# A change to a kernel

A Trainium2 kernel in Tile for eight cores. Each change is traced through the code before it is run; then its result is given, and at the end why.

## The inputs

From the reference program:

~~~python
kernel_name = 'mk_adaln_d1_jaxref_r2_bbaf8e'
~~~

The reference program's inputs, by name, type and shape, before any split over the cores:

~~~text
L0_attn_x: bfloat16 [4, 4096, 512]
L0_attn_w_in: bfloat16 [1024, 512]
L0_attn_b_in: bfloat16 [1024]
L0_attn_w_dt: bfloat16 [512, 512]
L0_attn_b_dt: bfloat16 [512]
L0_attn_A_log: bfloat16 [512, 16]
L0_attn_w_B: bfloat16 [16, 512]
L0_attn_b_B: bfloat16 [16]
L0_attn_w_C: bfloat16 [16, 512]
L0_attn_b_C: bfloat16 [16]
L0_attn_D: bfloat16 [512]
L0_attn_w_out: bfloat16 [512, 512]
L0_attn_b_out: bfloat16 [512]
L0_attn_gamma: bfloat16 [512]
L0_attn_beta: bfloat16 [512]
L0_ffn_Win: bfloat16 [512, 64]
L0_ffn_bin_: bfloat16 [64]
L0_ffn_W1: bfloat16 [64, 16]
L0_ffn_b1: bfloat16 [64, 16]
L0_ffn_W2: bfloat16 [64, 16]
L0_ffn_b2: bfloat16 [64]
L0_ffn_Wout: bfloat16 [64, 512]
L0_ffn_bout: bfloat16 [512]
L0_c: bfloat16 [4, 512]
L0_wmod: bfloat16 [512, 3072]
~~~

## The kernel

This version passes the check below. Parts that the changes do not touch are left out, as marked.

~~~python
import concourse.bass as bass
import concourse.tile as tile
from concourse import mybir
from concourse.libnrt import (
    PhysicalAddress,
    get_dma_mask_from_physical,
    logical_to_physical_core_id,
)
from contextlib import ExitStack
BF = mybir.dt.bfloat16
F32 = mybir.dt.float32
ALU = mybir.AluOpType
AF = mybir.ActivationFunctionType
PSUM = bass.MemoryType.PSUM
POOL = mybir.EngineType.Pool
SP = mybir.EngineType.SP
NOSYNC = mybir.DependencyInfo(mybir.DependencyClass.NoSync, mybir.DependencyReason.DATA)
P = 128
D = 512
KT = 4
N = 16
CH = [512, 1024, 1024, 1024, 512]
BASE = [sum(CH[:i]) for i in range(len(CH))]
# ... lines 24 to 29 stand in the diff
    ab = ("core_a", "core_b")
    return {
        "L0_attn_x": (ab, None, None),
        "L0_c": (ab, None),
# ... lines 34 to 42 left out
def kernel(tc, ins, outs):
# ... lines 44 to 47 left out
    es = ExitStack()
    with es:
        cpool = es.enter_context(tc.tile_pool(name="const", bufs=1))
        gath = [nc.dram_tensor(f"gath{c}", [8, CH[c] // 256, P, D], BF) for c in range(NCH)]
        cdram = [nc.dram_tensor(f"cdram{c}", [N, CH[c]], BF) for c in range(NCH)]
        def const(shape, dt, name):
            return cpool.tile(shape, dt, name=name)
        ident = const([P, P], BF, "ident")
        masks = {g_: const([P, P // g_, 8], BF, f"mask{g_}") for g_ in (1, 2)}
        wT = const([P, KT, 800], BF, "wT")
        woT = const([P, KT, D], BF, "woT")
        bX = const([P, 2], F32, "bX")
        bZ = const([P, 2], F32, "bZ")
        bDT = const([P, 2], F32, "bDT")
        bBC = const([32, 1], F32, "bBC")
        negA = const([P, 2, N], F32, "negA")
        diagD = const([P, 2, P], BF, "diagD")
        modT = const([P, 24], F32, "modT")
        ca1 = const([P, 4], F32, "ca1")
# ... lines 67 to 70 left out
        nmean = const([P, D], BF, "nmean")
# ... lines 72 to 76 left out
        W2b = const([P, 8, 64], BF, "W2b")
        b1c = const([P, 8], F32, "b1c")
        b2c = const([64, 1], F32, "b2c")
        wox = const([65, D], BF, "wox")
        cs = const([P, 4], BF, "cs")
        gts = [const([65, TM // 2], BF, f"gt{i}") for i in range(2)]
        yT = [const([P, 4, CH[c] // 2], BF, f"yT{c}") for c in range(NCH)]
        hTs = [const([P, KT * TM], BF, f"hT{i}") for i in range(2)]
        carry = [const([P, N], F32, f"carry{db}") for db in range(2)]
        hT = [hTs[c % 2][:, 0 : KT * CH[c]].rearrange("p (h k t) -> p h k t", h=2, k=KT) for c in range(NCH)]
        def hcols(c, k, h):
            return hT[c][:, h, k, :] if CH[c] > 512 else hT[c][:, :, k, :]
        xpool = es.enter_context(tc.tile_pool(name="xp", bufs=3))
        lnp = es.enter_context(tc.tile_pool(name="lnp", bufs=1))
        p4 = es.enter_context(tc.tile_pool(name="p4", bufs=4))
        mm = es.enter_context(tc.tile_pool(name="mm", bufs=2, space=PSUM))
        bps = es.enter_context(tc.tile_pool(name="bps", bufs=2, space=PSUM))
        yps = es.enter_context(tc.tile_pool(name="yps", bufs=1, space=PSUM))
        def mmt(shape, dt=F32):
            return mm.tile(shape, dt, name="mm")
        x0 = xpool.tile([P, 4, D], BF, name="x")
        nc.sync.dma_start(out=x0[:], in_=x[0, 0:512, :].rearrange("(i p) d -> p i d", p=P))
        ST = {c: {} for c in range(NCH)}
        nc.gpsimd.memset(nhalf[:], -0.5)
        def ln_stats(c, xt, nt):
            st = ST[c]
            sm = p4.tile([P, 4], F32, name="sm")
            ss = p4.tile([P, 4], F32, name="ss")
            xn = lnp.tile([P, 4, D], BF, name="xn")
            nb = p4.tile([P, 4], F32, name="nb")
            me = p4.tile([P, 4], F32, name="me")
            rs = p4.tile([P, 4], F32, name="rs")
            junk = lnp.tile([P, D], BF, name="junk")
            work = []
            def a(i):
                def f():
                    nc.scalar.activation(junk[:], xt[:, i, :], AF.Identity, accum_out=sm[:, i : i + 1])
                return f
            def b():
                nc.gpsimd.tensor_scalar(nb[:, 0:nt], sm[:, 0:nt], -SQ / 512.0, None, ALU.mult)
                nc.gpsimd.tensor_scalar(me[:, 0:nt], sm[:, 0:nt], 1.0 / 512.0, None, ALU.mult)
            def s(i):
                def f():
                    nc.scalar.activation(junk[:], xt[:, i, :], AF.Square, bias=nb[:, i : i + 1], scale=SQ, accum_out=ss[:, i : i + 1])
                return f
            def r():
                nc.gpsimd.tensor_scalar(ss[:, 0:nt], ss[:, 0:nt], EPS, None, ALU.add)
                nc.gpsimd.tensor_tensor(rs[:, 0:nt], ss[:, 0:nt], nhalf[:, 0:nt], ALU.pow)
            def n(i):
                def f():
                    nc.vector.tensor_scalar(xn[:, i, :], xt[:, i, :], me[:, i : i + 1], rs[:, i : i + 1], ALU.subtract, ALU.mult)
                return f
            work += [a(i) for i in range(nt)] + [b] + [s(i) for i in range(nt)] + [r] + [n(i) for i in range(nt)]
            st["xn"] = xn
            return work
        pid = nc.sync.partition_id()
        half = nc.sync.snap(pid % 2)
        with tc.tile_pool(name="setup", bufs=1) as sp:
# ... lines 135 to 205 left out
                    nc.tensor.transpose(pt[:, i * P : (i + 1) * P], ST[0]["xn"][:, i, k * P : (k + 1) * P], ident[:])
# ... lines 207 to 224 left out
            nc.vector.tensor_scalar(negA[:], negA[:], -1.0, None, ALU.mult)
            Df = stile([P, 2], F32, "Df")
            nc.vector.tensor_copy(Df[:], Db[:])
            for db in range(2):
                nc.vector.tensor_scalar(diagD[:, db, :], ident[:], Df[:, db : db + 1], None, ALU.mult)
        mk = lambda name, bufs: es.enter_context(tc.tile_pool(name=name, bufs=bufs, reuse_waits="tile"))
# ... lines 231 to 238 stand in the diff
                shared_outs=[t[:] for t in yT] + [t[:] for t in hTs] + [t[:, :, :, :] for t in gath],
                sems=3 * NCH,
            )
        )
        def late_setup(lp):
            def lt(shape, dt, name):
                return lp.tile(shape, dt, name=name)
# ... lines 246 to 248 left out
            wm = {}
            sm = {}
            def c0():
                nc.gpsimd.memset(onesf[:], 1.0)
                nc.gpsimd.memset(nmean[:], -1.0 / 512.0)
                nc.gpsimd.memset(mcol[:], 1.0 / 512.0)
                nc.gpsimd.tensor_copy(iof[:], ident[:])
                nc.gpsimd.memset(e0[:], 0.0)
# ... lines 257 to 263 stand in the diff
            def ldm(i):
                wm[i] = lt([P, KT, D], BF, "wm")
                nc.sync.dma_start(out=wm[i][:], in_=g["wmod"][:, i * D : (i + 1) * D].rearrange("(t p) d -> p t d", p=P))
            def loads():
                ldm(2)
                small("gam", [P, 4], g["a_gamma"][:].rearrange("(t p) -> p t", p=P))
                small("bet", [P, 4], g["a_beta"][:].rearrange("(t p) -> p t", p=P))
                small("wo", [P, KT, D], g["a_w_out"][:, :].rearrange("(t p) d -> p t d", p=P))
                small("boutB", [P, D], g["a_b_out"][:].partition_broadcast(P))
                small("win", [P, KT, 64], g["f_Win"][:, :].rearrange("(t p) m -> p t m", p=P))
                small("w1", [64, N], g["f_W1"][:, :])
                small("w2", [64, N], g["f_W2"][:, :])
                small("b1b", [P, 8], g["f_b1"][:, :].flatten().rearrange("(g p) -> p g", p=P))
                small("b2b", [64, 1], g["f_b2"][:].unsqueeze(1))
                small("binb", [64, 1], g["f_bin_"][:].unsqueeze(1))
# ... lines 279 to 290 stand in the diff
                m = lt([P, 4], F32, "clm")
                nc.vector.tensor_scalar(s[:], src, 0.0, 2.0, ALU.is_ge, ALU.mult)
                nc.vector.scalar_tensor_tensor(m[:], src, -1.0, src, ALU.mult, ALU.max)
                nc.vector.tensor_scalar(m[:], m[:], 0.25, None, ALU.max)
                nc.vector.scalar_tensor_tensor(dst, s[:], -1.0, m[:], ALU.add, ALU.mult)
# ... lines 296 to 302 left out
            def wo_tr(k):
                def f():
                    pt = mmt([P, D], BF)
                    for t in range(4):
                        nc.tensor.transpose(pt[:, t * P : (t + 1) * P], sm["wo"][:, t, k * P : (k + 1) * P], ident[:])
                    mu = lt([P, 1], F32, "mu")
                    jk = lt([P, D], BF, "jk")
# ... lines 310 to 324 stand in the diff
                gg = lt([P, 4], F32, "gg")
                nc.vector.tensor_tensor(gg[:], gac[:], sm["gam"][:], ALU.mult)
# ... lines 327 to 336 stand in the diff
                pt = rows(gbc)
                woxf = lt([65, D], F32, "woxf")
                nc.vector.tensor_tensor(woxf[:], sm["woxr"][:], pt[0:65, :], ALU.mult)
# ... lines 340 to 346 stand in the diff
                sbb = lt([P, 4], BF, "sbb")
                nc.vector.tensor_copy(sbb[:], modT[:, 12:16])
                wf = lt([P, KT, 64], F32, "wf")
                for k in range(KT):
                    nc.vector.tensor_scalar(wf[:, k, :], sm["win"][:, k, :], cb1[:, k : k + 1], None, ALU.mult)
# ... lines 352 to 354 left out
                nc.vector.tensor_tensor(sbias[:], pt[:], sm["binb"][:], ALU.add)
                pt = mmt([P, 64])
                for k in range(KT):
                    nc.tensor.matmul(pt[:], onesf[:], wf[:, k, :], start=(k == 0), stop=(k == KT - 1))
                wm_ = lt([P, 64], F32, "wmean")
# ... lines 360 to 366 stand in the diff
                nc.gpsimd.tensor_tensor(E1[:].rearrange("m g (a i) -> m (g a) i", i=N), m64, sm["w1"][:].unsqueeze(1).to_broadcast([64, 64, N]), ALU.mult)
                nc.gpsimd.tensor_tensor(E2[:].rearrange("m g (a i) -> m (g a) i", i=N), m64, sm["w2"][:].unsqueeze(1).to_broadcast([64, 64, N]), ALU.mult)
                pt = mmt([P, 8, 64], BF)
                for q in range(8):
                    nc.tensor.transpose(pt[:, q, :], E2[:, q, :], ident[0:64, 0:64])
# ... lines 372 to 385 stand in the diff
                me = lg % 8
                base = lg - me
                node = arm.node_id_4
                def target(r):
                    ph = logical_to_physical_core_id(base + r, node, trn_type="TRN2")
                    pa = PhysicalAddress.from_phys(ph, node_id=node)
                    m = get_dma_mask_from_physical(int(arm) % 128, ph)
                    return dict(pid=pa.pnc, routing_id=arm.pa.rid, dma_engine_mask=_pick(m, ENG))
                yield me, target
        def load_own(c):
            nt = CH[c] // 256
            t = xpool.tile([P, 4, D], BF, name="x")
            nc.sync.dma_start(
# ... lines 399 to 584 stand in the diff
                        st["yG"] = pc.tile([P, 4, D], BF, name="yG")
# ... lines 586 to 616 stand in the diff
                        st["x1T"] = pc.tile([P, KT, TM // 2], BF, name="x1T")
# ... lines 618 to 631 stand in the diff
                        nc.tensor.matmul(pt[:, i, 0:65], st["x1T"][:, k, i * P : (i + 1) * P], winc[:, k, :], start=(k == 0), stop=(k == KT - 1))
                    for k in range(KT):
                        nc.tensor.matmul(pt[:, i, 65:66], st["sq"][:, k, i * P : (i + 1) * P], mcol[:], start=(k == 0), stop=(k == KT - 1))
                s = pc.tile([P, 4, 64], BF, name="s0")
                mv = p4.tile([P, 4, 2], F32, name="mv")
                nc.vector.tensor_copy(mv[:, 0:nt], pt[:, 0:nt, 64:66])
                nc.vector.tensor_copy(s[:, 0:nt], pt[:, 0:nt, 0:64])
                rs = p4.tile([P, 4], F32, name="rs2")
                nc.gpsimd.tensor_tensor(rs[:, 0:nt], mv[:, 0:nt, 0], mv[:, 0:nt, 0], ALU.mult)
# ... lines 641 to 681 stand in the diff
                    cc.remote_dma(gath[c][me, :, :, :].rearrange("i p d -> p i d"), st["o"][:, 0:nt, :], remote_sem=sem, **target(0))
                    if me == 0:
                        cc.wait_inc(sem, 8 * ENG, acquire=[gath[c][:, :, :, :]])
                        nc.sync.dma_start(
# ... lines 686 to 727 stand in the diff
~~~

## The check

Each version is built for the chip and then run in the instruction-level simulator with its race detector on. The run must end, and the outputs must be finite and agree with the reference within bounds. A version can fail by a data race, a semaphore race, a deadlock, NaN or inf, wrong values, a read of memory that it has not written, or a refusal by the build. The simulator fills memory that was never written with NaN and refuses most reads of bytes that still belong to an earlier tile. Tile gives a tile its slot at its first write; tiles of one tag take their slots in the order in which the code first writes them, while other ready work may be reordered; a deadlock over slots is found when the kernel is built. The race detector takes semaphore waits and drains, with what follows from them, as order. Queue order serves between TensorE's matmuls and transposes, except in the row-tile case below; on another engine it does not order a compute instruction's write after an earlier compute instruction's read, whatever the distance. It also counts as data races, when nothing orders them, two engines on one PSUM bank and 32-partition quadrant, reads included; two matmuls from different row tiles of one tiling mode into one bank and quadrant; and two Pool instructions in which different Q7 cores both read or both write the same 16 partitions, the cores being counted from each operand's start partition. A wait on an engine's compute instruction covers its earlier compute instructions. Most reads of SBUF or PSUM bytes last written under another tensor's name are refused, padding included.

## Change 1, to the kernel above

~~~diff
--- before.py
+++ after.py
@@ -24,6 +24,9 @@
 NCH = len(CH)
 TM = max(CH)
 ENG = 8
+NDA = 5
+LA = 4
+NC_ = 5
 EPS = 1e-5
 SQ = 512.0 ** -0.5
 def input_shard_spec():
@@ -231,8 +234,8 @@
         p1 = mk("p1", 1)
         p2 = mk("p2", 2)
         p3 = mk("p3", 3)
-        pda = mk("pda", 4)
-        p6 = mk("p6", 5)
+        pda = mk("pda", NDA)
+        p6 = mk("p6", NC_)
         cc = es.enter_context(
             tc.collective(
                 replica_groups=[list(range(8))],
@@ -257,7 +260,7 @@
                 nc.gpsimd.memset(e0[0:1, :], 1.0)
                 for gt in gts:
                     nc.gpsimd.memset(gt[64:65, :], 1.0)
-            work.append(c0)
+            work.append((0, c0))
             def small(name, shape, src):
                 sm[name] = lt(shape, BF, name)
                 nc.sync.dma_start(out=sm[name][:], in_=src)
@@ -279,12 +282,12 @@
                 sm["woxr"] = lt([65, D], BF, "woxr")
                 nc.sync.dma_start(out=sm["woxr"][0:64, :], in_=g["f_Wout"][:, :])
                 nc.sync.dma_start(out=sm["woxr"][64:65, :], in_=g["f_bout"][:].unsqueeze(0))
-            work.append(loads)
+            work.append((0, loads))
             def mods(i):
                 def f():
-                    if i not in wm:
-                        ldm(i)
                     mod_cols(wm[i], 0, i)
+                    if i < 5:
+                        ldm(i + 1)
                 return f
             def clamp(src, dst):
                 s = lt([P, 4], F32, "cls")
@@ -310,15 +313,15 @@
                     nc.scalar.activation(jk[:], pt[:], AF.Identity, scale=-1.0 / 512.0, accum_out=mu[:])
                     nc.scalar.activation(woT[:, k, :], pt[:], AF.Identity, bias=mu[:])
                 return f
-            work.append(mods(2))
+            work.append((5, mods(2)))
             for k in range(KT):
-                work.append(wo_tr(k))
+                work.append((6 + 2 * k, wo_tr(k)))
             def bo():
                 mu = lt([P, 1], F32, "mu")
                 jk = lt([P, D], BF, "jk")
                 nc.scalar.activation(jk[:], sm["boutB"][:], AF.Identity, scale=-1.0 / 512.0, accum_out=mu[:])
                 nc.scalar.activation(boutR[:], sm["boutB"][:], AF.Identity, bias=mu[:])
-            work.append(bo)
+            work.append((13, bo))
             def ga():
                 gac = lt([P, 4], F32, "gac")
                 clamp(modT[:, 8:12], gac[:])
@@ -327,10 +330,10 @@
                 nc.vector.tensor_tensor(Btc[:], gac[:], sm["bet"][:], ALU.mult)
                 pt = rows(gg)
                 nc.scalar.copy(Gm[:], pt[:])
-            work.append(ga)
-            work.append(mods(3))
-            work.append(mods(4))
-            work.append(mods(5))
+            work.append((14, ga))
+            work.append((16, mods(3)))
+            work.append((19, mods(4)))
+            work.append((23, mods(5)))
             def gb():
                 gbc = lt([P, 4], F32, "gbc")
                 clamp(modT[:, 20:24], gbc[:])
@@ -340,7 +343,7 @@
                 pt = rows(Btc)
                 nc.vector.tensor_tensor(woxf[64:65, :], woxf[64:65, :], pt[64:65, :], ALU.add)
                 nc.scalar.copy(wox[:], woxf[:])
-            work.append(gb)
+            work.append((30, gb))
             def wi():
                 cb1 = lt([P, 4], F32, "cb1")
                 nc.vector.tensor_scalar(cb1[:], modT[:, 16:20], 1.0, None, ALU.add)
@@ -360,7 +363,7 @@
                 nc.vector.tensor_scalar(wm_[:], pt[:], 1.0 / 512.0, None, ALU.mult)
                 nc.vector.tensor_tensor(winc[:, :, 0:64], wf[:], wm_[:].unsqueeze(1).to_broadcast([P, KT, 64]), ALU.subtract)
                 nc.vector.memset(winc[:, :, 64:65], 1.0 / 512.0)
-            work.append(wi)
+            work.append((26, wi))
             def e12():
                 m64 = ident[0:64, 0:64].unsqueeze(2).to_broadcast([64, 64, N])
                 E2 = lt([64, 8, P], BF, "E2")
@@ -372,14 +375,8 @@
                 nc.scalar.copy(W2b[:], pt[:])
                 nc.gpsimd.tensor_copy(b1c[:], sm["b1b"][:])
                 nc.gpsimd.tensor_copy(b2c[:], sm["b2b"][:])
-            work.append(e12)
+            work.append((28, e12))
             return work
-        act = {"last": None}
-        def chain(ins):
-            if act["last"] is not None:
-                tc.add_manual_dep(ins.ins, act["last"].ins.name, NOSYNC, reason="act table order")
-            act["last"] = ins
-            return ins
         def arms(engines):
             for arm in tc.SwitchCoreId(engines, n=512):
                 lg = arm.logical
@@ -399,186 +396,144 @@
                 out=t[:, 0:nt, :], in_=x[0, bass.ds(half * (CH[c] // 2) + BASE[c], CH[c] // 2), :].rearrange("(i p) d -> p i d", p=P)
             )
             ST[c]["x"] = t
-        def phaseA1(c):
+        NS = 32 * NCH
+        sched = {}
+        def at(slot, f):
+            sched.setdefault(slot, []).append(f)
+        def planA12(c, o):
             st = ST[c]
-            nt = CH[c] // 256
-            return ln_stats(c, st["x"], nt)
-        def phaseA2(c):
-            st = ST[c]
-            T = CH[c]
-            th = T // 2
+            th = CH[c] // 2
             nt = th // P
-            work = []
+            fs = ln_stats(c, st["x"], nt)
+            fa, fb, fsq, fr, fn = fs[:nt], fs[nt], fs[nt + 1 : 2 * nt + 1], fs[2 * nt + 1], fs[2 * nt + 2 :]
+            for i in range(nt):
+                at(o + i // 2, fa[i])
+                at(o + 2 + i // 2, fsq[i])
+                at(o + 6 + i // 2, fn[i])
+            at(o + 1, fb)
+            at(o + 3, fr)
             def tr(k):
                 def f():
                     if k == 0:
-                        st["hres"] = p2.tile([P, KT * TM // 2], BF, name="hres")[:, 0 : KT * th].rearrange("p (k t) -> p k t", k=KT)
+                        st["hres"] = p3.tile([P, KT * TM // 2], BF, name="hres")[:, 0 : KT * th].rearrange("p (k t) -> p k t", k=KT)
                     pt = mmt([P, th], BF)
                     for i in range(nt):
                         nc.tensor.transpose(pt[:, i * P : (i + 1) * P], st["xn"][:, i, k * P : (k + 1) * P], ident[:])
-                    nc.scalar.activation(st["hres"][:, k, 0:th], pt[:], AF.Identity, bias=modT[:, k : k + 1], scale=ca1[:, k : k + 1])
-                return f
-            work += [tr(k) for k in range(KT)]
+                    nc.scalar.activation(st["hres"][:, k, :], pt[:], AF.Identity, bias=modT[:, k : k + 1], scale=ca1[:, k : k + 1])
+                return f
+            for k in range(KT):
+                at(o + 8 + k // 2, tr(k))
             def send():
                 for me, target in arms([POOL]):
-                    hf = me % 2
-                    dst = hT[c][:, hf, :, :]
+                    dst = hT[c][:, me % 2, :, :]
                     cc.remote_dma(dst, st["hres"], remote_sem=cc.sems[2 * NCH + c], **target(me ^ 1))
                     cc.remote_dma(dst, st["hres"], remote_sem=cc.sems[2 * NCH + c], **target(me))
-                cc.wait_inc(cc.sems[2 * NCH + c], 2 * ENG, acquire=[hT[c]], expected_ns=4000)
-            work.append(send)
-            return work
-        def phaseA3(c):
+                cc.wait_inc(cc.sems[2 * NCH + c], 2 * ENG, acquire=[hT[c]])
+            at(o + 11, send)
+        def partsA3(c):
             st = ST[c]
             T = CH[c]
             J = T // P
             nh = T // 512
-            work = []
-            def bcproj():
-                cT = p1.tile([32, TM], BF, name="cT")
-                for h in range(nh):
+            def bc(h):
+                def f():
+                    if h == 0:
+                        st["cT"] = p1.tile([32, TM], BF, name="cT")
+                    cT = st["cT"]
                     pt = mmt([32, 512])
                     for k in range(KT):
                         nc.tensor.matmul(pt[:], wT[:, k, 768:800], hcols(c, k, h), start=(k == 0), stop=(k == KT - 1))
                     nc.scalar.activation(cT[:, h * 512 : (h + 1) * 512], pt[:], AF.Identity, bias=bBC[:])
-                nc.sync.dma_start(out=cdram[c][:, :], in_=cT[16:32, 0:T])
-                st["C"] = []
-                for q in range(16):
-                    cq = p6.tile([P, 2 * TM], BF, name="C")
-                    cv = cq[:, 0 : 2 * T].rearrange("p (e t) -> p e t", e=2)
-                    nc.sync.dma_start(out=cv, in_=cdram[c][q % 8 * 2 : q % 8 * 2 + 2, :].partition_broadcast(P))
-                    st["C"].append(cv)
+                    if h == nh - 1:
+                        nc.sync.dma_start(out=cdram[c][:, :], in_=cT[16:32, 0:T])
+                return f
+            def btr():
                 pt = mmt([P, J, N], BF)
                 for j in range(J):
-                    nc.tensor.transpose(pt[:, j, :], cT[0:16, j:T:J], ident[0:16, 0:16])
+                    nc.tensor.transpose(pt[:, j, :], st["cT"][0:16, j:T:J], ident[0:16, 0:16])
                 bt = p2.tile([P, 8, N], BF, name="bt")
                 nc.vector.tensor_copy(bt[:, 0:J], pt[:])
                 st["bt"] = bt
-                st["dg"] = [None, None]
-            def proj(m):
+            def proj(m, h):
                 db, kind = m % 2, m // 2
-                def f(h):
-                    def f_():
-                        if h == 0:
-                            st["xs" if kind == 0 else "zs" if kind == 1 else "dt", db] = p3.tile([P, TM], BF, name=("xs", "zs", "dt")[kind])
-                        t = st["xs" if kind == 0 else "zs" if kind == 1 else "dt", db]
-                        pt = mmt([P, 512])
-                        for k in range(KT):
-                            nc.tensor.matmul(pt[:], wT[:, k, m * P : (m + 1) * P], hcols(c, k, h), start=(k == 0), stop=(k == KT - 1))
-                        o = t[:, h * 512 : (h + 1) * 512]
-                        if kind == 0:
-                            nc.scalar.activation(o, pt[:], AF.Identity, bias=bX[:, db : db + 1])
-                        elif kind == 1:
-                            chain(nc.scalar.activation(o, pt[:], AF.Silu, bias=bZ[:, db : db + 1]))
-                        else:
-                            chain(nc.scalar.activation(o, pt[:], AF.Softplus, bias=bDT[:, db : db + 1]))
-                    return f_
-                return [f(h) for h in range(nh)]
-            def group():
-                for m in (4, 5, 2, 3):
-                    for f in proj(m):
-                        f()
+                key = (("xs", "zs", "dt")[kind], db)
+                def f():
+                    if h == 0:
+                        st[key] = p3.tile([P, TM], BF, name=key[0])
+                    pt = mmt([P, 512])
+                    for k in range(KT):
+                        nc.tensor.matmul(pt[:], wT[:, k, m * P : (m + 1) * P], hcols(c, k, h), start=(k == 0), stop=(k == KT - 1))
+                    fn = (AF.Identity, AF.Silu, AF.Softplus)[kind]
+                    return nc.scalar.activation(st[key][:, h * 512 : (h + 1) * 512], pt[:], fn, bias=(bX, bZ, bDT)[kind][:, db : db + 1])
+                return f
             def dtx(db):
                 def f():
                     u = p1.tile([P, TM], BF, name="u")
                     nc.vector.tensor_tensor(u[:, 0:T], st["dt", db][:, 0:T], st["xs", db][:, 0:T], ALU.mult)
+                    st["u"] = u
+                def f2():
+                    u = st["u"]
                     pt = mmt([P, J, P], BF)
                     for j in range(J):
                         nc.tensor.transpose(pt[:, j, :], u[:, j:T:J], ident[:])
                     ut = p3.tile([P, 8, P], BF, name="ut")
                     nc.scalar.copy(ut[:, 0:J], pt[:])
                     st["ut", db] = ut
-                return f
-            def diag(hn, j0):
-                def f():
-                    if j0 == 0:
-                        st["dg"][hn] = p1.tile([P, 4096], BF, name=f"dg{hn}")[:].rearrange("p (j r e) -> p j r e", j=J, e=8)
-                    dg = st["dg"][hn]
-                    for j in range(j0, j0 + 4):
-                        nc.vector.tensor_tensor(
-                            dg[:, j], masks[T // 512][:], st["bt"][:, j, hn * 8 : hn * 8 + 8].unsqueeze(1).to_broadcast([P, P * 512 // T, 8]), ALU.mult
-                        )
-                return f
-            work.append(bcproj)
-            work += proj(0) + proj(1)
-            work.append(group)
-            work += [diag(0, j0) for j0 in range(0, J, 4)]
-            work.append(dtx(0))
-            work += [diag(1, j0) for j0 in range(0, J, 4)]
-            work.append(dtx(1))
-            return work
-        def scan_step(c, db, n):
-            st = ST[c]
-            T = CH[c]
-            J = T // P
-            G = T // 512
-            RG = P // G
-            nh = T // 512
-            if n == 0:
-                st["y"] = yps.tile([P, TM], F32, name="y")
-                for hh in range(nh):
-                    nc.tensor.matmul(st["y"][:, hh * 512 : (hh + 1) * 512], diagD[:, db, :], st["xs", db][:, hh * 512 : (hh + 1) * 512], start=True, stop=False)
-            y = st["y"]
-            bt = bps.tile([P, TM], F32, name="b")
-            dg = st["dg"][n // 8]
-            for j in range(J):
-                for q in range(G):
-                    nc.tensor.matmul(
-                        bt[:, q * 512 + j : q * 512 + 512 : J],
-                        st["ut", db][q * RG : (q + 1) * RG, j, :],
-                        dg[q * RG : (q + 1) * RG, j, :, n % 8],
-                        start=True,
-                        stop=True,
+                return f, f2
+            def diag(hn, q):
+                def f():
+                    if q == 0:
+                        st["dg", hn] = p1.tile([P, 4096], BF, name=f"dg{hn}")[:].rearrange("p (j r e) -> p j r e", j=J, e=8)
+                    jj = J // 4
+                    rg = P * 512 // T
+                    nc.vector.tensor_tensor(
+                        st["dg", hn][:, q * jj : (q + 1) * jj],
+                        masks[T // 512][:].unsqueeze(1).to_broadcast([P, jj, rg, 8]),
+                        st["bt"][:, q * jj : (q + 1) * jj, hn * 8 : hn * 8 + 8].unsqueeze(2).to_broadcast([P, jj, rg, 8]),
+                        ALU.mult,
                     )
-            dA = pda.tile([P, TM], F32, name="dA")
-            chain(nc.scalar.activation(dA[:, 0:T], st["dt", db][:, 0:T], AF.Exp, scale=negA[:, db, n : n + 1]))
-            if n % 2 == 0:
-                ht = p3.tile([P, 2 * TM], BF, name="h")
-                st["h"] = ht[:, 0 : 2 * T].rearrange("p (e t) -> p e t", e=2)
-            h = st["h"]
-            nc.vector.tensor_tensor_scan(
-                h[:, n % 2, :],
-                dA[:, 0:T],
-                bt[:, 0:T],
-                carry[db][:, n : n + 1] if c else 0.0,
-                ALU.mult,
-                ALU.add,
-            )
-            if n % 2 == 1:
-                if c < NCH - 1:
-                    nc.gpsimd.tensor_copy(carry[db][:, n - 1 : n + 1], h[:, :, T - 1])
-                nc.gpsimd.tensor_tensor(h, h, st["C"][db * 8 + n // 2], ALU.mult)
-                for e in range(2):
-                    for hh in range(nh):
-                        nc.tensor.matmul(
-                            y[:, hh * 512 : (hh + 1) * 512],
-                            ident[:],
-                            h[:, e, hh * 512 : (hh + 1) * 512],
-                            start=False,
-                            stop=(n == N - 1 and e == 1),
-                        )
-            if n == N - 1:
-                if db == 0:
-                    st["yz"] = [p1.tile([P, TM], BF, name=f"yz{hh}")[:, 0:T].rearrange("p (e t) -> p e t", e=2) for hh in range(2)]
-                for hh in range(2):
-                    th = T // 2
-                    nc.vector.tensor_tensor(st["yz"][hh][:, db, :], y[:, hh * th : (hh + 1) * th], st["zs", db][:, hh * th : (hh + 1) * th], ALU.mult)
-        def exchange(c):
-            st = ST[c]
-            th = CH[c] // 2
-            for me, target in arms([POOL]):
-                hf = me % 2
-                dst = yT[c][:, 2 * hf : 2 * hf + 2, :]
-                cc.remote_dma(dst, st["yz"][1 - hf], remote_sem=cc.sems[c], **target(me ^ 1))
-                cc.remote_dma(dst, st["yz"][hf], remote_sem=cc.sems[c], **target(me))
-        def phaseC1(c, pc):
+                return f
+            return bc, btr, proj, dtx, diag, nh
+        hold = {"on": False, "q": []}
+        def emit_exp(f):
+            if hold["on"]:
+                hold["q"].append(f)
+            else:
+                f()
+        def planA3(c, o):
+            bc, btr, proj, dtx, diag, nh = partsA3(c)
+            for h in range(nh):
+                at(o + 15 + h, bc(h))
+            at(o + 17, btr)
+            for h in range(nh):
+                at(o + 17 + h, proj(0, h))
+                at(o + 19 + h, proj(1, h))
+            def on():
+                hold["on"] = True
+            def off():
+                hold["on"] = False
+                for f in hold["q"]:
+                    f()
+                hold["q"].clear()
+            grp = [proj(m, h) for m in (4, 5, 2, 3) for h in range(nh)]
+            at(o + 22, on)
+            for i, f in enumerate(grp):
+                at(o + 22 + i // 2, f)
+            at(o + 22 + (len(grp) - 1) // 2, off)
+            for db in range(2):
+                f1, f2 = dtx(db)
+                at(o + 26 + 2 * db, f1)
+                at(o + 27 + 2 * db, f2)
+            for q in range(4):
+                at(o + 24 + q, diag(0, q))
+                at(o + 32 + q, diag(1, q))
+        def planC(c, o, pc, tail=False):
             st = ST[c]
             th = CH[c] // 2
             nt = th // P
-            work = []
             def wait():
                 cc.wait_inc(cc.sems[c], 2 * ENG, acquire=[yT[c][:]], block_collective=True)
-            work.append(wait)
+            at(o + 10, wait)
             def pre(i):
                 def f():
                     if i == 0:
@@ -586,31 +541,29 @@
                         st["ss"] = p4.tile([P, 4], F32, name="ss2")
                     pt = mmt([P, D])
                     for k in range(KT):
-                        nc.tensor.matmul(pt[:], yT[c][:, k, i * P : (i + 1) * P], woT[:, k, :], start=(k == 0), stop=False)
+                        nc.tensor.matmul(pt[:], st["hres"][:, k, i * P : (i + 1) * P], nmean[:], start=(k == 0), stop=False)
+                    for k in range(KT):
+                        nc.tensor.matmul(pt[:, k * P : (k + 1) * P], st["hres"][:, k, i * P : (i + 1) * P], ident[:], start=False, stop=False)
                     nc.tensor.matmul(pt[:], e0[:], boutR[:], start=False, stop=False)
                     for k in range(KT):
-                        nc.tensor.matmul(pt[:], st["hres"][:, k, i * P : (i + 1) * P], nmean[:], start=False, stop=False)
-                    for k in range(KT):
-                        nc.tensor.matmul(pt[:, k * P : (k + 1) * P], st["hres"][:, k, i * P : (i + 1) * P], ident[:], start=False, stop=(k == KT - 1))
+                        nc.tensor.matmul(pt[:], yT[c][:, k, i * P : (i + 1) * P], woT[:, k, :], start=False, stop=(k == KT - 1))
                     junk = pc.tile([P, D], BF, name="junk2")
                     nc.scalar.activation(junk[:], pt[:], AF.Square, scale=SQ, accum_out=st["ss"][:, i : i + 1])
                     nc.vector.tensor_tensor(st["yG"][:, i, :], pt[:], Gm[:], ALU.mult)
                 return f
-            work += [pre(i) for i in range(nt)]
+            for i in range(nt):
+                at(o + 11 + i, pre(i))
             def r1():
                 rs = p4.tile([P, 4], F32, name="rs1")
                 nc.gpsimd.tensor_scalar(rs[:, 0:nt], st["ss"][:, 0:nt], EPS, None, ALU.add)
                 nc.gpsimd.tensor_tensor(rs[:, 0:nt], rs[:, 0:nt], nhalf[:, 0:nt], ALU.pow)
+                st["rs1"] = rs
+            def d1():
                 st["dg1"] = pc.tile([P, 4, P], BF, name="dg1")
                 for i in range(nt):
-                    nc.vector.tensor_scalar(st["dg1"][:, i, :], ident[:], rs[:, i : i + 1], None, ALU.mult)
-            work.append(r1)
-            return work
-        def phaseC2(c, pc):
-            st = ST[c]
-            th = CH[c] // 2
-            nt = th // P
-            work = []
+                    nc.vector.tensor_scalar(st["dg1"][:, i, :], ident[:], st["rs1"][:, i : i + 1], None, ALU.mult)
+            at(o + 10 + nt, r1)
+            at(o + 13 + nt, d1)
             def x1(k):
                 def f():
                     if k == 0:
@@ -618,14 +571,15 @@
                         st["sq"] = pc.tile([P, KT, TM // 2], BF, name="sq")
                     pt = mmt([P, th])
                     for i in range(nt):
-                        o = pt[:, i * P : (i + 1) * P]
-                        nc.tensor.matmul(o, st["yG"][:, i, k * P : (k + 1) * P], st["dg1"][:, i, :], start=True, stop=False)
-                        nc.tensor.matmul(o, st["x"][:, i, k * P : (k + 1) * P], ident[:], start=False, stop=True)
+                        ob = pt[:, i * P : (i + 1) * P]
+                        nc.tensor.matmul(ob, st["yG"][:, i, k * P : (k + 1) * P], st["dg1"][:, i, :], start=True, stop=False)
+                        nc.tensor.matmul(ob, st["x"][:, i, k * P : (k + 1) * P], ident[:], start=False, stop=True)
                     nc.scalar.activation(st["x1T"][:, k, 0:th], pt[:], AF.Identity, bias=Btc[:, k : k + 1])
                     nc.scalar.activation(st["sq"][:, k, 0:th], pt[:], AF.Square, bias=Btc[:, k : k + 1])
                 return f
-            work += [x1(k) for k in range(KT)]
-            def s0():
+            for k in range(KT):
+                at(o + 18 + k, x1(k))
+            def s0a():
                 pt = mmt([P, 4, 66])
                 for i in range(nt):
                     for k in range(KT):
@@ -641,41 +595,49 @@
                 nc.gpsimd.tensor_tensor(rs[:, 0:nt], mv[:, 0:nt, 1], rs[:, 0:nt], ALU.subtract)
                 nc.gpsimd.tensor_scalar(rs[:, 0:nt], rs[:, 0:nt], 0.0, EPS, ALU.max, ALU.add)
                 nc.gpsimd.tensor_tensor(rs[:, 0:nt], rs[:, 0:nt], nhalf[:, 0:nt], ALU.pow)
-                dg2 = pc.tile([P, 4, P], BF, name="dg2")
+                st["s0"], st["rs2"] = s, rs
+            def s0b():
+                st["dg2"] = pc.tile([P, 4, P], BF, name="dg2")
                 for i in range(nt):
-                    nc.vector.tensor_scalar(dg2[:, i, :], ident[:], rs[:, i : i + 1], None, ALU.mult)
-                st["s0"], st["dg2"] = s, dg2
+                    nc.vector.tensor_scalar(st["dg2"][:, i, :], ident[:], st["rs2"][:, i : i + 1], None, ALU.mult)
             def sT():
                 pt = mmt([64, th])
                 for i in range(nt):
                     nc.tensor.matmul(pt[:, i * P : (i + 1) * P], st["s0"][:, i, :], st["dg2"][:, i, :], start=True, stop=True)
                 st["s"] = pc.tile([64, TM // 2], BF, name="s")
                 nc.scalar.activation(st["s"][:, 0:th], pt[:], AF.Identity, bias=sbias[:])
-            work += [s0, sT]
+            at(o + 22, s0a)
+            at(o + 25, s0b)
+            at(o + 26, sT)
             def ffn(q):
                 def f():
                     if q == 0:
-                        st["g"] = mmt([64, th])
+                        st["rl", 0] = pc.tile([P, KT, TM // 2], BF, name="x1T")
+                        st["rl", 1] = pc.tile([P, KT, TM // 2], BF, name="sq")
                     pt = mmt([P, th])
                     nc.tensor.matmul(pt[:], E1[:, q, :], st["s"][:, 0:th], start=True, stop=True)
-                    rl = pc.tile([P, TM // 2], BF, name=f"rl{q % 2}")
-                    nc.scalar.activation(rl[:, 0:th], pt[:], AF.Relu, bias=b1c[:, q : q + 1])
-                    nc.tensor.matmul(st["g"][:], W2b[:, q, :], rl[:, 0:th], start=(q == 0), stop=(q == 7))
-                    if q == 7:
-                        nc.scalar.activation(gts[c % 2][0:64, 0:th], st["g"][:], AF.Identity, bias=b2c[:])
-                return f
-            work += [ffn(q) for q in range(8)]
+                    nc.scalar.activation(st["rl", q // 4][:, q % 4, 0:th], pt[:], AF.Relu, bias=b1c[:, q : q + 1])
+                return f
+            for q in range(8):
+                at(o + 27 + q // 2, ffn(q))
+            def gacc():
+                pt = mmt([64, th])
+                for q in range(8):
+                    nc.tensor.matmul(pt[:], W2b[:, q, :], st["rl", q // 4][:, q % 4, 0:th], start=(q == 0), stop=(q == 7))
+                nc.scalar.activation(gts[c % 2][0:64, 0:th], pt[:], AF.Identity, bias=b2c[:])
+            at(o + 32, gacc)
             def fin(i):
                 def f():
                     if i == 0:
-                        st["o"] = pc.tile([P, 4, D], BF, name="sq")
+                        st["o"] = pc.tile([P, 4, D], BF, name="x1T")
                     pt = mmt([P, D])
                     nc.tensor.matmul(pt[:], st["dg1"][:, i, :], st["yG"][:, i, :], start=True, stop=False)
                     nc.tensor.matmul(pt[:], ident[:], st["x"][:, i, :], start=False, stop=False)
                     nc.tensor.matmul(pt[:], gts[c % 2][:, i * P : (i + 1) * P], wox[:], start=False, stop=True)
                     nc.scalar.copy(st["o"][:, i, :], pt[:])
                 return f
-            work += [fin(i) for i in range(nt)]
+            for i in range(nt):
+                at(o + 34 + i, fin(i))
             def send():
                 sem = cc.sems[NCH + c]
                 for me, target in arms([POOL, SP]):
@@ -686,42 +648,157 @@
                             out=out[:, BASE[c] : BASE[c] + CH[c], :].rearrange("b t d -> b (t d)"),
                             in_=gath[c][:, :, :, :].rearrange("(b h) i p d -> b (h i p d)", h=2),
                         )
-            work.append(send)
-            return work
-        def res0():
-            ST[0]["hres"] = p2.tile([P, KT * TM // 2], BF, name="hres")[:, 0 : KT * 256].rearrange("p (k t) -> p k t", k=KT)
-            nc.sync.dma_start(out=ST[0]["hres"], in_=hT[0][:, bass.ds(half, 1), :, :].rearrange("p o k t -> p (o k) t"))
-        for f in phaseA3(0):
+            at(o + 39, send)
+        steps = [(c, db, n) for c in range(NCH) for db in range(2) for n in range(N)]
+        R = {}
+        def emit_b(s):
+            if s >= NS:
+                return
+            c, db, n = steps[s]
+            st, T = ST[c], CH[c]
+            J, G = T // P, T // 512
+            RG = P // G
+            bt = bps.tile([P, TM], F32, name="b")
+            dg = st["dg", n // 8]
+            for j in range(J):
+                for q in range(G):
+                    nc.tensor.matmul(
+                        bt[:, q * 512 + j : q * 512 + 512 : J],
+                        st["ut", db][q * RG : (q + 1) * RG, j, :],
+                        dg[q * RG : (q + 1) * RG, j, :, n % 8],
+                        start=True,
+                        stop=True,
+                    )
+            R["b", s] = bt
+        def exp_of(s):
+            def f():
+                c, db, n = steps[s]
+                dA = pda.tile([P, TM], F32, name="dA")
+                nc.scalar.activation(dA[:, 0 : CH[c]], ST[c]["dt", db][:, 0 : CH[c]], AF.Exp, scale=negA[:, db, n : n + 1])
+                R["dA", s] = dA
+            return f
+        def emit_c(k):
+            if k >= NS // 2:
+                return
+            c, db, n = steps[2 * k]
+            T = CH[c]
+            cv = p6.tile([P, 2 * TM], BF, name="C")[:, 0 : 2 * T].rearrange("p (e t) -> p e t", e=2)
+            nc.sync.dma_start(out=cv, in_=cdram[c][n : n + 2, :].partition_broadcast(P))
+            R["C", k] = cv
+        def emit_scan(s):
+            c, db, n = steps[s]
+            T = CH[c]
+            k = s // 2
+            if s % 2 == 0:
+                R["h", k] = p3.tile([P, 2 * TM], BF, name="h")[:, 0 : 2 * T].rearrange("p (e t) -> p e t", e=2)
+            h = R["h", k]
+            nc.vector.tensor_tensor_scan(
+                h[:, n % 2, :], R.pop(("dA", s))[:, 0:T], R.pop(("b", s))[:, 0:T], carry[db][:, n : n + 1] if c else 0.0, ALU.mult, ALU.add
+            )
+            if s % 2 == 1:
+                if c < NCH - 1:
+                    nc.gpsimd.tensor_copy(carry[db][:, n - 1 : n + 1], h[:, :, T - 1])
+                nc.gpsimd.tensor_tensor(h, h, R.pop(("C", k)), ALU.mult)
+        def emit_y(k):
+            if k < 0 or k >= NS // 2:
+                return
+            c, db, n = steps[2 * k]
+            st, T = ST[c], CH[c]
+            nh = T // 512
+            if n == 0:
+                R["y"] = yps.tile([P, TM], F32, name="y")
+                for hh in range(nh):
+                    nc.tensor.matmul(R["y"][:, hh * 512 : (hh + 1) * 512], diagD[:, db, :], st["xs", db][:, hh * 512 : (hh + 1) * 512], start=True, stop=False)
+            h = R.pop(("h", k))
+            for e in range(2):
+                for hh in range(nh):
+                    nc.tensor.matmul(
+                        R["y"][:, hh * 512 : (hh + 1) * 512], ident[:], h[:, e, hh * 512 : (hh + 1) * 512], start=False, stop=(n == N - 2 and e == 1)
+                    )
+        def emit_yz(k):
+            if k < 0 or k >= NS // 2 or steps[2 * k][2] != N - 2:
+                return
+            c, db, n = steps[2 * k]
+            st, T = ST[c], CH[c]
+            th = T // 2
+            if db == 0:
+                st["yz"] = [p1.tile([P, TM], BF, name=f"yz{hh}")[:, 0:T].rearrange("p (e t) -> p e t", e=2) for hh in range(2)]
+            for hh in range(2):
+                nc.vector.tensor_tensor(st["yz"][hh][:, db, :], R["y"][:, hh * th : (hh + 1) * th], st["zs", db][:, hh * th : (hh + 1) * th], ALU.mult)
+        def exchange(c):
+            def f():
+                st = ST[c]
+                for me, target in arms([POOL]):
+                    hf = me % 2
+                    dst = yT[c][:, 2 * hf : 2 * hf + 2, :]
+                    cc.remote_dma(dst, st["yz"][1 - hf], remote_sem=cc.sems[c], **target(me ^ 1))
+                    cc.remote_dma(dst, st["yz"][hf], remote_sem=cc.sems[c], **target(me))
+            return f
+        def slot(s):
+            emit_b(s + 1)
+            if s + LA < NS:
+                emit_exp(exp_of(s + LA))
+            if s % 2 == 0:
+                emit_c(s // 2 + NC_ - 1)
+            if s < NS:
+                emit_scan(s)
+            for f in sched.pop(s, ()):
+                f()
+            if s % 2 == 0:
+                emit_y(s // 2 - 2)
+            else:
+                emit_yz((s - 1) // 2 - 2)
+        bc, btr, proj, dtx, diag, nh = partsA3(0)
+        last = None
+        for f in [bc(0), btr, proj(0, 0), proj(1, 0)]:
             f()
-        res0()
+        for f in [proj(m, 0) for m in (4, 5, 2, 3)]:
+            i = f()
+            if last is not None:
+                tc.add_manual_dep(i.ins, last.ins.name, NOSYNC, reason="act table order")
+            last = i
+        for q in range(4):
+            diag(0, q)()
+        for db in range(2):
+            f1, f2 = dtx(db)
+            f1()
+            f2()
+        for q in range(4):
+            diag(1, q)()
+        ST[0]["hres"] = p3.tile([P, KT * TM // 2], BF, name="hres")[:, 0 : KT * 256].rearrange("p (k t) -> p k t", k=KT)
+        for k in range(NC_ - 1):
+            emit_c(k)
+        nc.sync.dma_start(out=ST[0]["hres"], in_=hT[0][:, bass.ds(half, 1), :, :].rearrange("p o k t -> p (o k) t"))
+        load_own(1)
         load_own(0)
-        load_own(1)
-        def run_scan(c, fill):
-            steps = [(db, n) for db in range(2) for n in range(N)]
-            done = 0
-            for s, (db, n) in enumerate(steps):
-                scan_step(c, db, n)
-                want = min(len(fill), -(-len(fill) * (s + 1) // (len(steps) - 2)))
-                while done < want:
-                    fill[done]()
-                    done += 1
-            exchange(c)
-        with tc.tile_pool(name="late", bufs=1, reuse_waits="tile") as lp:
-            fill = late_setup(lp)
-            fill += phaseA1(1) + phaseA2(1) + phaseA3(1)
-            run_scan(0, fill)
-        pc = es.enter_context(tc.tile_pool(name="pc", bufs=1, reuse_waits="tile"))
-        for c in range(1, NCH):
-            fill = []
-            if c + 1 < NCH:
-                load_own(c + 1)
-                fill += phaseA1(c + 1)
-            fill += phaseC1(c - 1, pc)
-            if c + 1 < NCH:
-                fill += phaseA2(c + 1)
-            fill += phaseC2(c - 1, pc)
-            if c + 1 < NCH:
-                fill += phaseA3(c + 1)
-            run_scan(c, fill)
-        for f in phaseC1(NCH - 1, pc) + phaseC2(NCH - 1, pc):
-            f()
+        ENGS = {mybir.EngineType.PE, mybir.EngineType.Activation, mybir.EngineType.DVE, POOL, SP}
+        with tc.manual_schedule(engines=ENGS):
+            for s in range(LA):
+                exp_of(s)()
+            emit_b(0)
+            with tc.tile_pool(name="late", bufs=1, reuse_waits="tile") as lp:
+                for sl, f in late_setup(lp):
+                    at(sl, f)
+                planA12(1, 0)
+                planA3(1, 0)
+                for s in range(32):
+                    slot(s)
+            pc = es.enter_context(tc.tile_pool(name="pc", bufs=1, reuse_waits="tile"))
+            for c in range(1, NCH):
+                o = 32 * c
+                at(o + 5, exchange(c - 1))
+                if c + 1 < NCH:
+                    load_own(c + 1)
+                    planA12(c + 1, o)
+                    planA3(c + 1, o)
+                planC(c - 1, o, pc)
+                for s in range(o, o + 32):
+                    slot(s)
+            o = NS
+            at(o + 5, exchange(NCH - 1))
+            for s in range(NS, NS + 10):
+                slot(s)
+        planC(NCH - 1, o, pc)
+        for s in sorted(sched):
+            for f in sched[s]:
+                f()
~~~

### Trace

1. Hunks in diff order.
 - Constants `NDA = 5`, `LA = 4`, `NC_ = 5`; `pda` grows from 4 to 5 buffers, `p6` stays at 5.
 - `late_setup` entries become (slot, function) pairs, and `mods(i)` now prefetches `ldm(i + 1)`.
 - `chain` is removed, and with it the ordering edges between ACT-table users.
 - `phaseA1/A2/A3` become `planA12`, `partsA3` and `planA3`; `hres` moves from `p2` to `p3`; `diag` becomes one four-dimensional `tensor_tensor` per quarter.
 - `phaseC1/C2` become `planC`, with slots from o+10 to o+39; the relu tiles and `o` use tags `x1T` and `sq`; `g` is accumulated in one late loop.
 - `scan_step` is split into `emit_b`, `exp_of`, `emit_scan`, `emit_y` and `emit_yz`; `emit_c` takes over the C loads of `bcproj`.
 - `load_own(1)` now precedes `load_own(0)`.
 - The main loop runs under `tc.manual_schedule(engines=ENGS)` on PE, ACT, DVE, POOL and SP.

2. dA ring. Does `exp_of(s + LA)` lap the five slots? Slot 0 emits dA 4 while 0..3 are live. Slot 1 emits dA 5 into the slot of dA 0, whose scan was emitted in slot 0. With the hold, `on` runs in slot o+22 after dA 26 was emitted, and slots 23, 24 and 25 queue 27, 28 and 29. With nh=2 the group has 8 entries, so `off` is at o+22+3 = o+25 and flushes all three. dA 29 replaces 24, which was scanned in slot 24. Scan 27 finds its `R` entry. Closed.

3. C ring. At slot s (even), `emit_c(s // 2 + 4)` replaces k = s/2−1, multiplied by Pool in slot s−1. The first C of chunk c+1 is emitted at o+24, and `cdram[c+1]` is written by the last `bc(h)` at o+16. Consistent.

4. dg tiles, one buffer each. `dg0` of chunk c is last read by `emit_b(o+23)` in slot o+22, and its rewrite starts at o+24. `dg1` is last read in slot o+30 and rewritten at o+32..o+35; its first use is `emit_b(o+40)` in slot o+39. For T=1024 the shapes are jj=2, rg=64, and 8·64·8 = 4096 elements. The operands have three free dimensions, which is what three-dimensional tensor_tensor patterns offer. No fault here.

5. `p3` rings of three. `dt`, `xs`, `zs` and `ut` of chunk c+1 take the places of chunk c−1 db 1 and chunk c db 0. The tightest of these four is `zs`: chunk c db 0 is last read by `emit_yz` for k=16c+7, in slot o+19. The second zs tile is written from o+23 at the earliest. `hres` of c+1 (slot o+8) replaces c−2, whose `pre` ended one chunk earlier. All hold.

6. Late setup. `mods(2)` at 5 precedes `ga` at 14; `mods(4)` at 19 precedes `wi` at 26; `mods(5)` at 23 precedes `gb` at 30. Each `ldm(i + 1)` follows the reads of `wm[i]`. Everything is emitted before the `late` pool closes after slot 31.

7. `pc` tags. `x1T` is read last by `s0a` at o+22 and reused as `rl` from o+27. That is read by `gacc` at o+32 and reused as `o` from o+34, sent at o+39. The next `x1T` comes at o+50. `yG` is last read by `fin(3)` at o+37, and the next write comes at o+43. Sound.

8. The x ring: `xpool` has `bufs=3`, all under `name="x"`. The first writes in order are x0, own 1, own 0, own 2, own 3, own 4. How long does each live? `planC(c - 1, o, pc)` reads `st["x"]` in `x1(k)` at o+18..o+21 and in `fin(i)` at `o + 34 + i`. Here o = 32c, so the last reads of chunk c−1 fall in the next chunk's slots. Own 0 (nt=2) is read until slot 67, own 1 (nt=4) until slot 101, own 2 until slot 133. Previously all of `phaseC2(c - 1)` finished within chunk c's scan, so three buffers sufficed.

9. `load_own(2)`, emitted before slot 32, takes x0's slot, whose readers are done. `load_own(3)` is emitted before slot 64, when own 1, own 0 and own 2 hold all three slots. If the oldest slot must be used, it waits for own 1, which is read until slot 101. If any freed slot serves, it waits for own 0 (slot 67).

10. Does waiting for own 0 already stop things? `planA12(3, 64)` puts `fa[0]`, an ACT instruction reading own 3, in slot 64. It stands after `gacc` there, because planC(0) appended first. ACT then blocks. PE needs `fin(0)` in slot 66 and `fin(1)` in slot 67, each taking one `mm` tile. `mm` has two buffers, and gacc's ACT read frees the earlier ones, so both get slots. `emit_b(67)` and `emit_b(68)` need scans 65 and 66, with dA 65 and 66 emitted by slot 62. C tiles up to k=35 are already loaded. So PE reaches `fin(1)`, own 0 is released, and the load runs. Under the lenient reading this point survives.

11. `load_own(4)` is emitted at c=3, before slot 96. Own 1 lives until slot 101; own 2 is read in planC(2, 96) until slot 133; own 3 is read later still. All three slots are taken, and the first to be freed is own 1's, after `fin(3)` on PE in slot 101. `planA12(4, 96)` puts `fa[0]` and `fa[1]` in slot 96 on ACT, reading own 4.

12. ACT order from there: gacc (slot 96), then `fa[0]`, which waits for load 4. Behind it come exp 101 (slot 97) and the `nc.scalar.copy(st["o"]...)` of `fin(0)` (slot 98). PE takes `mm` tile A for `fin(0)` and tile B for `fin(1)` in slot 99. `fin(2)` in slot 100 needs a third `mm` tile, which only the copy of `fin(0)` can free. That copy stands behind `fa[0]`.

13. The cycle: `fa[0]` on own 4 → DMA load 4 → release of own 1 → `fin(2)` and `fin(3)` matmuls → `mm` slot → copy of `fin(0)` on ACT → behind `fa[0]`. Could ACT overtake? The Trainium skill gives ScalarE a strict FIFO queue, and the code puts ACT, PE and SP inside `manual_schedule`, whose name and engine list mean the emitted order is kept. The load is also held in its place on SP. If the strict-rotation reading of step 9 applies, the same cycle arises one chunk sooner.

14. Remaining places. `exchange(c - 1)` at o+5 follows `emit_yz` of k=16c−1 at o+3, and the `wait` at o+10 follows it. In `pre`, the nmean matmul starts the bank and all the rest accumulate with `start=False`, so there is one group per tile. Slots past NS return early in `emit_b`, `emit_c` and `emit_y`. Nothing here comes sooner.

15. Weighing: the finding rests on counts: four live x tiles against three buffers, with the freeing matmuls dependent on ACT work queued behind the blocked reader. It does not depend on timing or on which free slot is chosen. It would vanish only if the listed engines were reordered freely. The forecast is a deadlock over slots, found at build.

Verdict before the run: it deadlocks (chance of passing: 6 in 100).

### Result

The version deadlocked.

~~~text
concourse.bass_interp.DeadlockException: Deadlock detected!
Tile x_9419 (needed by I-9420, InstDMACopy from kernel.py::395) is waiting for a slot of tag 'x' (without tag= or offset=, a tile's tag is its name) of pool 'xp' (bufs=3); all of that tag's slots are held by x_2351, x_489, x_5516.
Tile mm_9585 (needed by I-9586, InstMatmult from kernel.py::634) is waiting for a slot of tag 'mm' (without tag= or offset=, a tile's tag is its name) of pool 'mm' (bufs=2); all of that tag's slots are held by mm_9519, mm_9553.
If the tiles on a line above must be live at the same time, raise bufs= for their tag or give some of them another tag.
Core 0, ins I-9448, InstDMACopy from kernel.py::686 deadlocked waiting for instruction I-9420, InstDMACopy from kernel.py::395 to start in instruction I-9448
Core 0, ins I-9463, InstActivation from kernel.py::116 deadlocked waiting for instruction I-9420, InstDMACopy from kernel.py::395 to complete in instruction I-9463
Core 0, ins I-9464, InstActivation from kernel.py::116 deadlocked waiting for instruction I-9463, InstActivation from kernel.py::116 to complete in instruction I-9464
Core 0, ins I-9464, InstActivation from kernel.py::116 deadlocked waiting for instruction I-9420, InstDMACopy from kernel.py::395 to complete in instruction I-9464
Core 0, ins I-9487, InstActivation from kernel.py::677 deadlocked waiting for instruction I-9464, InstActivation from kernel.py::116 to start in instruction I-9487
Core 0, ins I-9492, InstTensorScalarPtr from kernel.py::119 deadlocked waiting for instruction I-9463, InstActivation from kernel.py::116 to complete in instruction I-9492
Core 0, ins I-9492, InstTensorScalarPtr from kernel.py::119 deadlocked waiting for instruction I-9464, InstActivation from kernel.py::116 to complete in instruction I-9492
Core 0, ins I-9493, InstTensorScalarPtr from kernel.py::120 deadlocked waiting for instruction I-9463, InstActivation from kernel.py::116 to complete in instruction I-9493
[cut]
~~~

## Trying a fix

Steps 11 to 13 found this: x_9419 is own 4, x_489, x_2351 and x_5516 are the held tiles, and mm_9585 is the third `fin` tile. A fourth x slot is needed; `NC_` gives up the same 4096 bytes per partition.

~~~diff
--- before.py
+++ after.py
@@ -27,5 +27,5 @@
 NDA = 5
 LA = 4
-NC_ = 5
+NC_ = 4
 EPS = 1e-5
 SQ = 512.0 ** -0.5
@@ -90,5 +90,5 @@
         def hcols(c, k, h):
             return hT[c][:, h, k, :] if CH[c] > 512 else hT[c][:, :, k, :]
-        xpool = es.enter_context(tc.tile_pool(name="xp", bufs=3))
+        xpool = es.enter_context(tc.tile_pool(name="xp", bufs=4))
         lnp = es.enter_context(tc.tile_pool(name="lnp", bufs=1))
         p4 = es.enter_context(tc.tile_pool(name="p4", bufs=4))
~~~

Own 4 can take the slot of own 0, free after slot 67, so `fa[0]` no longer blocks ACT. Printed tiles suggest SBUF is nearly full; the exchange keeps its total unchanged. With `NC_` at 4, `emit_c` still replaces pair s/2-1, multiplied in slot s-1, and the next chunk's first C load moves to o+26, after `bc`. The main risk is a race or wrong value that the deadlock hid. Chance of passing: 75 in 100.

The patched version passed the check.

The run confirms that the deadlock is gone and that no race, wrong value or refusal follows; the patched version was not run on a chip. The patch cures the fault for the check. It gives up one pair of C prefetch. "A fourth x slot is needed" is too strong: by the same count, a load and statistics placed after `fin(3)` would also break this cycle, though that was not run. The `NC_` cut was not tested alone, and the remark on SBUF rests partly on left-out tiles.

## Why change 1 failed

A new tile can be written only when its tag has a free slot. When all slots are held, the work that frees the first of them must not need anything that stands behind the new tile's load or its reader on an engine kept in emitted order. The rule comes from the slot counts in the code and the start order in the message. Before the change, `phaseC2(c - 1)` ended within chunk c's scan, so `load_own(c + 1)` found only own c-1 and own c live, and three slots sufficed.

On a chip. The build stops while the instructions are being ordered, so no program exists and nothing reaches a chip.

The trace in hindsight. The forecast was right. Steps 11 to 13 decided it, and they hold. The result settles step 9's doubt: any freed slot serves, since `load_own(3)` got past. It also bears out step 13's reading of `manual_schedule`, which rested on its name.

Step 14 is false in "Slots past NS return early in `emit_b`, `emit_c` and `emit_y`". NS // 2 is 80, so `emit_y` still works in slots 160 (k=78) and 162 (k=79), and returns early from 164. This is harmless. Step 1 goes too far in saying that the ordering edges between ACT-table users go with `chain`: the four chunk-0 projections `proj(m, 0)` for m in (4, 5, 2, 3) still get `tc.add_manual_dep` edges. This does not bear on the deadlock. Step 9's claim that x0's readers are done rests partly on left-out setup lines. The patched version agrees with the count of four live own tiles: with `bufs=4` the check passes.

To carry over. When a rescheduling moves a tile's last read into a later chunk, recount how many tiles of that tag are live when the next load is emitted. If they fill `bufs`, check whether the reads that free one need work queued behind the new tile's load or its reader on an engine kept in emitted order.
